# A change to a kernel

A Trainium2 kernel in Tile for eight cores. Each change is traced through the code before it is run; then its result is given, and at the end why.

## The reference

~~~python
import numpy as np
import jax
import jax.numpy as jnp
def _softmax(x, axis=-1):
    return jax.nn.softmax(x, axis=axis)
def _gelu(x):
    return jax.nn.gelu(x, approximate=True)
def _silu(x):
    return jax.nn.silu(x)
def _sigmoid(x):
    return jax.nn.sigmoid(x)
def _layernorm(x, axis=-1, eps=1e-05):
    m = jnp.mean(x, axis=axis, keepdims=True)
    v = jnp.var(x, axis=axis, keepdims=True)
    return (x - m) / jnp.sqrt(v + eps)
def _scatter_add(tgt, idx, src, axis=0):
    return tgt.at[idx].add(src)
def _segment_sum(src, seg, n):
    return jax.ops.segment_sum(src, seg, n)
kernel_name = 'mk_adj_resnorm_d2_adj_r2_97d3ad'
def setup_float32(seed: int=0):
    np.random.seed(seed)
    _w = jnp.asarray
    def _rec_inputs():
        import jax
        import jax.numpy as jnp
        _gk = jax.random.key(0)
        x = -0.001003 + 1 * jax.random.normal(jax.random.fold_in(_gk, 1), (4096, 128), jnp.float32)
        _a = jax.random.bernoulli(jax.random.fold_in(_gk, 2), 0.000976562, (4096, 4096))
        _a = jnp.logical_or(_a, jnp.swapaxes(_a, -1, -2))
        _a = jnp.logical_or(_a, jnp.eye(4096, dtype=bool))
        _af = _a.astype(jnp.float32)
        _af = _af * jax.random.uniform(jax.random.fold_in(_gk, 3), (4096, 4096), jnp.float32, 0.05, 0.999999)
        adj = _af
        return (x, adj)
    x, adj = _rec_inputs()
    def _L0_gnn_setup():
        import jax, jax.numpy as jnp
        import numpy as np
        N = 3072
        HID = 128
        T = 350
        DENSITY = 0.05
        key = jax.random.key(0)
        k1, k2, k3, k4, k5, k6 = jax.random.split(key, 6)
        h = jax.random.normal(k1, (N, HID), dtype=jnp.float32)
        a = jax.random.uniform(k2, (N, N), dtype=jnp.float32)
        mask = jax.random.uniform(k3, (N, N)) < DENSITY
        adj = jnp.where(mask, a, 0.0)
        simlar = jax.random.normal(k4, (N, N), dtype=jnp.float32)
        s = 1.0 / np.sqrt(HID)
        W_proj = jax.random.uniform(k5, (HID, HID), minval=-s, maxval=s, dtype=jnp.float32)
        b_proj = jnp.zeros((HID,), dtype=jnp.float32)
        W_gcn = jax.random.uniform(k6, (HID, HID), minval=-s, maxval=s, dtype=jnp.float32)
        b_gcn = jnp.zeros((HID,), dtype=jnp.float32)
        return {'h': h, 'adj': adj, 'simlar': simlar, 'W_proj': W_proj, 'b_proj': b_proj, 'W_gcn': W_gcn, 'b_gcn': b_gcn}
    _L0_gnn_all = _L0_gnn_setup()
    _L0_gnn_in = {k: v for k, v in _L0_gnn_all.items() if k in ('W_proj', 'b_proj', 'W_gcn', 'b_gcn')}
    del _L0_gnn_all
    def _L1_gnn_setup():
        import jax, jax.numpy as jnp
        import numpy as np
        N = 4096
        IN_F = 128
        OUT_F = 128
        key = jax.random.key(0)
        ks = jax.random.split(key, 7)
        feats = jax.random.normal(ks[0], (N, IN_F), dtype=jnp.float32)
        node_adj = jax.random.normal(ks[1], (N, N), dtype=jnp.float32)
        edge_adj = jax.random.normal(ks[2], (N, N), dtype=jnp.float32)
        node_weight = jax.random.normal(ks[3], (2 * IN_F, OUT_F), dtype=jnp.float32) * 0.05
        node_bias = jax.random.normal(ks[4], (OUT_F,), dtype=jnp.float32) * 0.05
        edge_weight = jax.random.normal(ks[5], (IN_F, OUT_F), dtype=jnp.float32) * 0.05
        edge_bias = jax.random.normal(ks[6], (OUT_F,), dtype=jnp.float32) * 0.05
        return {'feats': feats, 'node_adj': node_adj, 'edge_adj': edge_adj, 'node_weight': node_weight, 'node_bias': node_bias, 'edge_weight': edge_weight, 'edge_bias': edge_bias}
    _L1_gnn_all = _L1_gnn_setup()
    _L1_gnn_in = {k: v for k, v in _L1_gnn_all.items() if k in ('node_weight', 'node_bias', 'edge_weight', 'edge_bias')}
    del _L1_gnn_all
    return {'x': x, 'adj': adj, 'L0_gnn_W_proj': _L0_gnn_in['W_proj'], 'L0_gnn_b_proj': _L0_gnn_in['b_proj'], 'L0_gnn_W_gcn': _L0_gnn_in['W_gcn'], 'L0_gnn_b_gcn': _L0_gnn_in['b_gcn'], 'L1_gnn_node_weight': _L1_gnn_in['node_weight'], 'L1_gnn_node_bias': _L1_gnn_in['node_bias'], 'L1_gnn_edge_weight': _L1_gnn_in['edge_weight'], 'L1_gnn_edge_bias': _L1_gnn_in['edge_bias']}
def reference_float32(x, adj, L0_gnn_W_proj, L0_gnn_b_proj, L0_gnn_W_gcn, L0_gnn_b_gcn, L1_gnn_node_weight, L1_gnn_node_bias, L1_gnn_edge_weight, L1_gnn_edge_bias):
    import jax
    import jax.numpy as jnp
    def _L0_gnn_ref(h, adj, simlar, W_proj, b_proj, W_gcn, b_gcn):
        import jax, jax.numpy as jnp
        import numpy as np
        N = 3072
        HID = 128
        T = 350
        DENSITY = 0.05
        sim = jnp.tanh(adj * simlar)
        filt = sim * (adj > 0).astype(sim.dtype)
        vals, idx = jax.lax.top_k(filt, T)
        nnz = jnp.sum(filt != 0, axis=1)
        keep = jnp.arange(T)[None, :] < nnz[:, None]
        rows = jnp.arange(filt.shape[0])[:, None]
        new_adj = jnp.zeros_like(filt).at[rows, idx].set(jnp.where(keep, vals, 0.0))
        h2 = jnp.tanh(h @ W_proj + b_proj)
        feat = jax.nn.relu(new_adj @ (h2 @ W_gcn) + b_gcn)
        return feat
    def _L1_gnn_ref(feats, node_adj, edge_adj, node_weight, node_bias, edge_weight, edge_bias):
        import jax, jax.numpy as jnp
        import numpy as np
        N = 4096
        IN_F = 128
        OUT_F = 128
        pos = jnp.matmul((node_adj > 0).astype(feats.dtype), feats)
        neg = jnp.matmul((node_adj < 0).astype(feats.dtype), feats)
        node_support = jnp.concatenate([pos, neg], axis=1)
        node_output = jnp.matmul(node_support, node_weight)
        node_output = node_output + node_bias * jnp.diagonal(edge_adj)[:, None]
        edge_support = jnp.matmul(edge_adj, feats)
        edge_output = jnp.matmul(edge_support, edge_weight)
        edge_output = edge_output + edge_bias * jnp.diagonal(node_adj)[:, None]
        return node_output + edge_output
    x = _layernorm(x + _L0_gnn_ref(x, adj, adj, L0_gnn_W_proj, L0_gnn_b_proj, L0_gnn_W_gcn, L0_gnn_b_gcn), axis=-1)
    x = _layernorm(x + _L1_gnn_ref(x, adj, adj, L1_gnn_node_weight, L1_gnn_node_bias, L1_gnn_edge_weight, L1_gnn_edge_bias), axis=-1)
    return x
_drawn_inputs = setup_float32
def setup_float32(seed=0):
    import zlib
    import numpy as np
    out = dict(_drawn_inputs(seed))
    spreads = {'L0_gnn_b_proj': (0.0, 0.1), 'L0_gnn_b_gcn': (0.0, 0.1)}
    factors = {'L1_gnn_node_bias': 4.151, 'L1_gnn_edge_bias': 3.981}
    for name, (base, spread) in spreads.items():
        noise = np.random.default_rng([zlib.crc32(name.encode()), seed]).standard_normal(out[name].shape)
        drawn = base * np.exp(spread * noise) if base else spread * noise
        out[name] = jnp.asarray(drawn.astype(out[name].dtype))
    for name, factor in factors.items():
        out[name] = (out[name] * factor).astype(out[name].dtype)
    return out
def setup_inputs():
    return {k: jnp.asarray(v).astype(jnp.bfloat16) for k, v in setup_float32(0).items()}
def reference(**inputs):
    out = reference_float32(**{k: v.astype(jnp.float32) for k, v in inputs.items()})
    return jax.tree.map(lambda v: v.astype(jnp.bfloat16), out)
~~~

## The kernel

This version passes the check below. Lines that stand in the diff are not repeated here, as marked.

~~~python
import concourse.bass as bass
from concourse import mybir
from concourse.masks import make_identity
BF = mybir.dt.bfloat16
F32 = mybir.dt.float32
ALU = mybir.AluOpType
ACTF = mybir.ActivationFunctionType
ENG = mybir.EngineType
GROUPS = [list(range(8))]
EPS = 1e-5
TOP = 350
LIMIT = 350.0
def input_shard_spec():
    return {
        "adj": (("core_a", "core_b", "hbm"), None),
        "x": (("core_a", "core_b", "hbm"), None),
    }
def kernel(tc, ins, outs):
    nc = tc.nc
    adj, x, out = ins["adj"], ins["x"], outs[0]
    with (
        tc.sbuf_pool(name="big", bufs=1) as big,
        tc.sbuf_pool(name="const", bufs=1) as const,
        tc.sbuf_pool(name="work", bufs=2) as work,
        tc.psum_pool(name="pw", bufs=2) as pw,
    ):
        row = lambda v: v.rearrange("(a o) -> a o", a=1)
        at = [big.tile([128, 32, 256], BF, name=f"at{h}") for h in range(2)]
        pmt = [big.tile([128, 32 * 256 + 16 * h], BF, name=f"pm{h}") for h in range(2)]
        pm = [t[:, 0:8192].rearrange("p (k i) -> p k i", i=256) for t in pmt]
        nm = [big.tile([128, 32, 256], BF, name=f"nm{h}") for h in range(2)]
        nats = {0: big.tile([128, 4096], BF, name="nat0"), 1: big.tile([128, 4096], BF, name="nat1")}
        xT = const.tile([128, 512], BF, name="xT")
        h2T = const.tile([128, 512], BF, name="h2T")
        Gm = const.tile([128, 4, 128], BF, name="Gm")
        G = big.tile([128, 8, 4, 128], BF, name="G")
        S = [big.tile([128, 32, 128], BF, name=f"S{q}") for q in range(2)] * 2
        wp = const.tile([128, 128], BF, name="wp")
        wg = const.tile([128, 128], BF, name="wg")
        bp = const.tile([128, 1], BF, name="bp")
        wr = const.tile([128, 3, 128], BF, name="wr")
        wl = const.tile([128, 3, 128], BF, name="wl")
        wd = const.tile([128, 5, 128], BF, name="wd")
        bg = const.tile([128, 128], BF, name="bg")
        bne = const.tile([128, 128], BF, name="bne")
        bnc = const.tile([128, 128], BF, name="bnc")
# ... lines 47 to 58 stand in the diff
            nc.sync.dma_start_transpose(
                out=at[q // 2][:, lo:hi, (q % 2) * 128:(q % 2 + 1) * 128],
                in_=adj[q * 128:(q + 1) * 128, lo * 128:hi * 128])
        def load_n(q, g):
            nc.sync.dma_start(out=nats[q][:, g * 1024:(g + 1) * 1024], in_=adj[q * 128:(q + 1) * 128, g * 1024:(g + 1) * 1024])
        def ln_a(src):
            st = work.tile([128, 6], F32, name="st")
            mv = work.tile([128, 2], F32, name="mv", bufs=4)
            ve = work.tile([128, 1], F32, name="ve")
            rs = work.tile([128, 1], F32, name="rs", bufs=4)
            nc.vector.bn_stats(st[:], src)
            nc.vector.bn_aggr(mv[:], st[:])
            nc.vector.tensor_scalar(ve[:], mv[:, 1:2], EPS, None, ALU.add)
            nc.gpsimd.tensor_tensor(rs[:], ve[:], mhalf[:, 0:1], ALU.pow)
            return mv, rs
        def u_piece(q, g, eng=nc.vector):
            h, o = q // 2, (q % 2) * 128
            src = at[h][:, g * 8:g * 8 + 8, o:o + 128]
            r = work.tile([128, 8, 128], BF, name="r", bufs=3)
            u = work.tile([128, 8, 128], BF, name="u", bufs=4)
            nc.vector.tensor_scalar(r[:], src, 0.0, None, ALU.max)
            if eng is nc.scalar:
                nc.scalar.activation(u[:], r[:], ACTF.Square)
            else:
                eng.tensor_tensor(u[:], r[:], r[:], ALU.mult)
            return lambda: nc.scalar.activation(S[q][:, g * 8:g * 8 + 8, :], u[:], ACTF.Tanh)
        l0 = {}
        def l0_mm(q, g):
            if g == 0:
                l0[q] = pw.tile([128, 512], F32, name="ps")
                nc.tensor.matmul(l0[q][:, :128], ones[:], bg[:], start=True, stop=False)
            for k in range(g * 8, g * 8 + 8):
                nc.tensor.matmul(l0[q][:, :128], S[q][:, k, :], G[:, k // 4, k % 4, :], start=False, stop=(k == 31))
        def l0_ln_a(q):
            ps = l0[q]
            y = work.tile([128, 128], F32, name="y", bufs=4)
            nc.vector.scalar_tensor_tensor(y[:], ps[:, :128], 0.0, xo[:, q, :], ALU.max, ALU.add)
            mv, rs = ln_a(y[:])
            return q, y, mv, rs
# ... lines 98 to 104 stand in the diff
            if eng is nc.scalar:
                nc.scalar.activation(v(dst[h]), v(at[h]), ACTF.Sign)
            else:
                nc.vector.tensor_scalar(v(dst[h]), v(at[h]), 0.0, None, (ALU.is_gt, ALU.is_lt)[m - 1])
        def exchange(dst, src, pat):
            with tc.collective(replica_groups=GROUPS, shared_outs=[dst], sems=1) as cc:
                n = cc.remote_dma_broadcast_einops(dst, src, remote_sem=cc.sems[0], repeat=pat)
                cc.wait_inc(cc.sems[0], n, acquire=[dst])
        def enter(q):
            cm = tc.collective(replica_groups=GROUPS, shared_outs=[every[q][:]], sems=1)
            return cm, cm.__enter__()
        def leave(q, cm, cc):
            n = cc.remote_dma_broadcast_einops(every[q][:], xp[q][:], remote_sem=cc.sems[0], repeat="R p f -> S p R f")
            cc.wait_inc(cc.sems[0], n, acquire=[every[q][:]])
            cm.__exit__(None, None, None)
        def evac(eng, dst, src):
            if eng is nc.scalar:
                nc.scalar.copy(dst, src)
            else:
                nc.vector.tensor_copy(dst, src)
        with tc.manual_schedule(engines={ENG.PE, ENG.Pool, ENG.DVE, ENG.Activation, ENG.SP}):
            with tc.psum_pool(name="pa", bufs=1, reuse_waits="tile") as pa:
                acc = [[pa.tile([128, 256], F32, name=f"acc{m}0")] for m in range(3)]
                mats = [at, pm, nm]
                def l1_mm(e, m, h, last=3, lo=0, hi=256, rs=range(8)):
                    for r in rs:
                        nc.tensor.matmul(acc[m][h][:, lo:hi], every[e][:, r, :], mats[m][h][:, r * 4 + e, lo:hi],
# ... lines 132 to 137 stand in the diff
                make_identity(nc, ident[:])
                nc.gpsimd.dma_start(out=bp[:], in_=ins["L0_gnn_b_proj"].rearrange("(p a) -> p a", a=1))
# ... lines 140 to 154 stand in the diff
                        tp = pe.tile([128, 8, 128], BF, name="tp", bufs=3)
                        for k in range(8):
                            kk = g * 8 + k
                            nc.tensor.transpose(tp[:, k, :], nats[q][:, kk * 128:(kk + 1) * 128], ident[:])
                        tps[q, g] = tp
                    def ev(eng, q, g):
                        o = (q % 2) * 128
                        evac(eng, at[q // 2][:, g * 8:(g + 1) * 8, o:o + 128], tps[q, g][:])
                    V, A = nc.vector, nc.scalar
                    def keep_warm(n):
                        for g in range(n):
                            nc.tensor.matmul(acc[2][0][:, 0:128], ones[:], ones[:], start=True, stop=True)
                    keep_warm(21)
                    tp = pe.tile([128, 8, 128], BF, name="tp", bufs=3)
# ... lines 169 to 174 stand in the diff
                    tr(0, 0)
                    ev(V, 0, 0)
                    ps = pw.tile([128, 512], F32, name="ps")
                    for t in range(4):
                        nc.tensor.matmul(ps[:, t * 128:(t + 1) * 128], h2T[:, t * 128:(t + 1) * 128], wg[:], start=True, stop=True)
                    nc.scalar.copy(Gm[:].rearrange("p a b -> p (a b)"), ps[:])
                    exchange(G[:], Gm[:], "R p t o -> S p R t o")
                    tr(0, 1)
                    ev(A, 0, 1)
                    u_piece(0, 0)()
                    nc.vector.memset(nats[1][:, 1024:1025], 0.0)
                    for g in (1, 2, 3):
                        load_n(1, g)
                    tr(0, 2)
                    tr(0, 3)
                    ev(V, 0, 2)
# ... lines 191 to 207 stand in the diff
                    nw, ew = ins["L1_gnn_node_weight"], ins["L1_gnn_edge_weight"]
                    nc.sync.dma_start(out=wr[:, 0, :], in_=ew[:, :])
                    nc.sync.dma_start(out=wr[:, 1:3, :], in_=nw.rearrange("(s p) o -> p s o", s=2))
# ... lines 211 to 218 stand in the diff
                    l0_mm(0, 2)
                    l0_mm(0, 3)
                    tr(1, 1)
                    ln0 = l0_ln_a(0)
                    ev(V, 1, 1)
                    tr(1, 2)
                    tr(1, 3)
                    fin0 = l0_ln_b(ln0)
                    ev(A, 1, 2)
                    ev(A, 1, 3)
                    exchange(every[0][:], xp[0][:], "R p f -> S p R f")
                    load_t(2, 8, 32)
                    u_piece(1, 1)()
                    l0_mm(1, 0)
                    u_piece(1, 2)()
                    u_piece(1, 3)()
                    fin0()
                    mask(V, 1, 0, 0)
                    mask(V, 2, 0, 0)
                    u_piece(2, 0, nc.scalar)()
                    mask(V, 1, 0, 1)
                    l1_mm(0, 0, 0)
                    l0_mm(1, 1)
                    l0_mm(1, 2)
                    l1_mm(0, 1, 0, rs=range(0, 4))
                    l0_mm(1, 3)
                    ln1 = l0_ln_a(1)
                    l1_mm(0, 1, 0, rs=range(4, 8))
                    q2, q3 = (0, 128), (128, 256)
                    mask(V, 1, 1, 0, *q2)
                    fin1 = l0_ln_b(ln1)
                    exchange(every[1][:], xp[1][:], "R p f -> S p R f")
                    load_t(3)
                    l1_mm(0, 2, 0)
                with tc.psum_pool(name="pb", bufs=1, reuse_waits="tile") as pb:
# ... lines 254 to 277 stand in the diff
                    l0_mm(2, 0)
                    l1_mm(0, 2, 1, 3, *q2)
                    s22 = u_piece(2, 2, nc.gpsimd)
                    u_piece(2, 1)()
                    s22()
                    u_piece(2, 3)()
                    fin1()
                    mask(V, 2, 0, 1)
                    mask(V, 1, 1, 1, *q2)
                    l1_mm(1, 0, 0)
                    l1_mm(1, 1, 0)
                    for g in (1, 2, 3):
                        l0_mm(2, g)
                    l1_mm(1, 2, 0)
# ... lines 292 to 298 stand in the diff
                    mask(A, 2, 1, 0, *q3)
                    for m in range(3):
                        l1_mm(1, m, 1, 3, *q2)
                    fin2 = l0_ln_b(ln2)
                    leave(2, cm, cc)
                    s32 = u_piece(3, 2, nc.gpsimd)
                    u_piece(3, 0)()
                    u_piece(3, 1)()
                    s32()
                    u_piece(3, 3)()
                    mask(V, 1, 1, 0, *q3)
                    mask(V, 1, 1, 1, *q3)
                    fin2()
                    mask(V, 1, 0, 3)
                    mask(V, 2, 0, 3)
                    mask(A, 2, 1, 1, *q3)
                    for e in range(2):
                        l1_mm(e, 0, 1, 3, *q3)
                    l1_mm(0, 2, 1, 3, *q3)
                    l1_mm(2, 0, 0)
                    l1_mm(2, 1, 0)
                    l0_mm(3, 0)
                    l0_mm(3, 1)
                    l0_mm(3, 2)
                    l0_mm(3, 3)
                    cm, cc = enter(3)
                    ln3 = l0_ln_a(3)
                    l1_mm(2, 2, 0)
                    mask(V, 1, 1, 2)
                    fin3 = l0_ln_b(ln3)
                    leave(3, cm, cc)
                    for e in range(2):
                        l1_mm(e, 1, 1, 3, *q3)
                    l1_mm(1, 2, 1, 3, *q3)
                    l1_mm(2, 0, 1)
                    mask(A, 2, 1, 2)
                    mask(A, 2, 1, 3)
                    fin3()
                    mask(V, 1, 1, 3)
                    prep2()
                    allf = [const.tile([128, 8, 2, 128], BF, name=f"allf{h}") for h in range(2)]
                    nc.scalar.activation(warm[:], epst[:], ACTF.Sqrt)
                    xT3 = const.tile([128, 128], BF, name="xT3")
                    ym = const.tile([128, 128], BF, name="ym")
                    ya = const.tile([128, 8, 128], BF, name="ya")
                    flags = const.tile([1, 8, 2], BF, name="flags")
                    cnt = const.tile([1, 4], F32, name="cnt")
# ... lines 346 to 362 stand in the diff
                            if h not in accs:
                                accs[h] = work.tile([128, 3, 256], BF, name="accs")
# ... lines 365 to 375 stand in the diff
                                in_=allf[h][ps].rearrange("p r t f -> p r (t f)"))
# ... lines 377 to 403 stand in the diff
                                for u in range(2):
                                    sem, dst = cc.sems[1 + t * 2 + g * 2 + u], allf[1][lo:lo + n, :, u, :]
                                    inc = cc.remote_dma_broadcast_einops(dst, fin[g * 2 * n + u:(g + 1) * 2 * n:2, :], remote_sem=sem, repeat="R p f -> S p R f")
                                    cc.wait_inc(sem, inc, acquire=[dst])
                            for g in range(pieces):
                                store(queues[g % 2], 1, slice(t * 64 + g * n, t * 64 + g * n + n))
                        ps = pw.tile([128, 1024], BF, name="ps")
                        nc.tensor.transpose(ps[:, 0:128], xp[3][:], ident[:])
                        nc.vector.tensor_copy(xT3[:], ps[:, 0:128])
                        l1_mm(3, 1, 0)
                        l1_mm(3, 0, 0)
                        cp(V, 1, 0)
                        ps = pw.tile([128, 512], F32, name="ps")
                        nc.tensor.matmul(ps[:, 0:128], xT3[:], wd[:, 4, :], start=True, stop=True)
                        nc.vector.tensor_copy(ym[:], ps[:, 0:128])
                        inc = cc.remote_dma_broadcast_einops(ya[:], ym[:], remote_sem=cc.sems[9], repeat="R p f -> S p R f")
                        cc.wait_inc(cc.sems[9], inc, acquire=[ya[:]])
                        l1_mm(3, 2, 0)
                        bias(0, [pw.tile([128, 512], F32, name="ps") for t in range(2)])
                        cp(V, 0, 0)
                        cp(V, 2, 0)
                        count(0)
                        l1_mm(2, 1, 1, rs=range(0, 4))
                        for t in range(2):
                            for m in (1, 0, 2):
                                proj(0, t, m)
                        ln_out(cc, (nc.sync, nc.sync))
                        l1_mm(2, 1, 1, rs=range(4, 8))
                        l1_mm(2, 2, 1)
                        l1_mm(3, 1, 1)
                        cp(A, 1, 1)
                        count(1)
                        nc.vector.tensor_scalar(mine[:], cnt[:, 0:2], LIMIT, None, ALU.is_gt)
                        inc = cc.remote_dma_broadcast_einops(flags[:], mine[:], remote_sem=cc.sems[8], repeat="R p f -> S p R f")
                        cc.wait_inc(cc.sems[8], inc, acquire=[flags[:]])
                        l1_mm(3, 2, 1, 3, 0, 128)
                        cp(A, 2, 1)
                        l1_mm(3, 0, 1, 3, 0, 128)
                        cp(V, 0, 1, 0, 128)
                        cp(V, 0, 1, 128, 256)
                        bias(1, [acc[0][0], acc[1][0]])
                        for t in range(2):
                            for m in (1, 2):
                                proj(1, t, m, False)
                        proj(1, 0, 0, True)
                        tail = acc[2][0][:, 0:128]
# ... lines 450 to 464 stand in the diff
                        v8 = const.tile([128, 8], F32, name="v8")
                        nc.vector.memset(rem[:, 4096:4098], 2.0)
                        for q in range(4):
                            nc.gpsimd.dma_start(out=nats[0][:], in_=adj[q * 128:(q + 1) * 128, :])
                            nc.vector.tensor_scalar(rem[:, 0:4096], nats[0][:], 0.0, None, ALU.max)
                            nc.vector.tensor_tensor(rem[:, 0:4096], rem[:, 0:4096], nats[0][:], ALU.mult)
                            nc.scalar.activation(filt, rem[:, 0:4096], ACTF.Tanh)
                            nc.vector.tensor_copy(rem[:, 0:4096], filt)
                            nc.vector.memset(rem[:, 4096:4098], 2.0)
                            for i in range((TOP + 2) // 8):
                                nc.vector.max(v8[:], rem[:, 0:4098])
                                nc.vector.match_replace(rem[:, 0:4098], v8[:], rem[:, 0:4098], -1.0)
                            nc.vector.tensor_scalar(rem[:, 0:4096], rem[:, 0:4096], 0.0, None, ALU.max)
                            nc.vector.tensor_tensor(nats[1][:], filt, rem[:, 0:4096], ALU.subtract)
                            for g in range(4):
                                tp = pw.tile([128, 8, 128], BF, name="ps")
                                for k in range(8):
                                    kk = g * 8 + k
                                    nc.tensor.transpose(tp[:, k, :], nats[1][:, kk * 128:(kk + 1) * 128], ident[:])
                                nc.vector.tensor_copy(S[q][:, g * 8:(g + 1) * 8, :], tp[:])
                            for g in range(4):
                                l0_mm(q, g)
                            f = l0_ln_b(l0_ln_a(q))
                            f()
                            exchange(every[q][:], xp[q][:], "R p f -> S p R f")
                        for h in range(2):
                            for e in range(4):
                                mask(V, 1, h, e)
                        for h in range(2):
# ... lines 494 to 507 stand in the diff
                                else:
                                    ln_half(cc2, 0, (nc.gpsimd, nc.gpsimd), 1)
                                    ln_half(cc2, 1, (nc.gpsimd, nc.gpsimd), 2)
~~~

## The check

Each version is built for the chip and then run in the instruction-level simulator with its race detector on. The run must end, and the outputs must be finite and agree with the reference within bounds. A version can fail by a data race, a semaphore race, a deadlock, NaN or inf, wrong values, a read of memory that it has not written, or a refusal by the build. The simulator fills memory that was never written with NaN and refuses most reads of bytes that still belong to an earlier tile. Tile gives a tile its slot at its first write; tiles of one tag take their slots in the order in which the code first writes them, while other ready work may be reordered; a deadlock over slots is found when the kernel is built.

## Change 1, to the kernel above

~~~diff
--- before.py
+++ after.py
@@ -47,12 +47,12 @@
         diag = const.tile([128, 512], BF, name="diag")
         ones = const.tile([128, 128], BF, name="ones")
         ident = const.tile([128, 128], BF, name="ident")
-        sel = const.tile([128, 2, 2, 128], BF, name="sel")
+        db = const.tile([128, 512], BF, name="db")
         xo = const.tile([128, 4, 128], BF, name="xo")
         mhalf = const.tile([128, 4], F32, name="mhalf")
         epst = const.tile([128, 1], F32, name="epst")
         warm = const.tile([128, 1], F32, name="warm")
-        x1 = [const.tile([128, 128], BF, name=f"x1{q}") for q in range(4)]
+        xb = [const.tile([128, 128], BF, name=f"xb{q}") for q in range(4)]
         xp = [const.tile([128, 128], BF, name=f"xp{q}") for q in range(4)]
         every = [const.tile([128, 8, 128], BF, name=f"every{q}") for q in range(4)]
         def load_t(q, lo=0, hi=32):
@@ -98,7 +98,11 @@
         def l0_ln_b(a):
             q, y, mv, rs = a
             nc.vector.tensor_scalar(xp[q][:, 1:128], y[:, 1:128], mv[:, 0:1], rs[:], ALU.subtract, ALU.mult)
-            return lambda: nc.gpsimd.tensor_scalar(x1[q][:], y[:], mv[:, 0:1], rs[:], ALU.subtract, ALU.mult)
+            def fin():
+                x1 = work.tile([128, 128], F32, name="x1")
+                nc.gpsimd.tensor_scalar(x1[:], y[:], mv[:, 0:1], rs[:], ALU.subtract, ALU.mult)
+                nc.gpsimd.tensor_tensor(xb[q][:], x1[:], db[:, q * 128:(q + 1) * 128], ALU.add)
+            return fin
         def mask(eng, m, h, e, lo=0, hi=256):
             dst = (None, pm, nm)[m]
             v = lambda a: a[:].rearrange("p (r e) i -> p e r i", e=4)[:, e, :, lo:hi]
@@ -132,6 +136,7 @@
                                          start=(e == 0 and r == 0 and lo == 0), stop=(e == last and r == 7))
                 nc.vector.memset(ones[:], 1.0)
                 nc.vector.memset(epst[:], EPS)
+                nc.vector.memset(bne[:], 0.0)
                 nc.sync.dma_start(out=xo[:], in_=x[:, :].rearrange("(t p) f -> p t f", p=128))
                 nc.scalar.dma_start(out=wp[:], in_=ins["L0_gnn_W_proj"][:, :])
                 nc.sync.dma_start(out=wg[:], in_=ins["L0_gnn_W_gcn"][:, :])
@@ -140,15 +145,23 @@
                 for g in range(4):
                     load_n(0, g)
                 load_n(1, 0)
+                nc.scalar.dma_start(out=bne[0:1, :], in_=row(ins["L1_gnn_node_bias"]))
+                nc.scalar.dma_start(out=bne[1:2, :], in_=row(ins["L1_gnn_edge_bias"]))
                 nc.scalar.activation(warm[:], epst[:], ACTF.Tanh)
                 nc.vector.memset(bg[:], 0.0)
                 nc.vector.memset(mhalf[:], -0.5)
                 for q in range(4):
                     nc.vector.memset(xp[q][:], 1.0)
-                nc.vector.memset(bne[:], 0.0)
-                nc.vector.memset(sel[:], 0.0)
                 nc.vector.memset(diag[:], 0.0)
                 nc.gpsimd.dma_start(out=bg[0:1, :], in_=row(ins["L0_gnn_b_gcn"]))
+                pid = nc.sync.partition_id()
+                flat = adj[:, :].flatten()
+                body = flat[bass.ds(pid * 512, 511 * 4097)].rearrange("(a b) -> a b", b=4097)[:, 0:1].rearrange("a b -> b a")
+                last = flat[bass.ds(pid * 512 + 511 * 4097, 1)].rearrange("(a b) -> a b", b=1)
+                with nc.allow_non_contiguous_dma(reason="diagonal"):
+                    for r in range(2):
+                        nc.sync.dma_start(out=diag[r:r + 1, 0:511], in_=body)
+                        nc.sync.dma_start(out=diag[r:r + 1, 511:512], in_=last)
                 with tc.psum_pool(name="pe", bufs=1, reuse_waits="tile") as pe:
                     tps = {}
                     def tr(q, g):
@@ -169,6 +182,9 @@
                     for t in range(4):
                         nc.tensor.transpose(tp[:, t, :], xo[:, t, :], ident[:])
                     nc.vector.tensor_copy(xT[:], tp[:, 0:4, :].rearrange("p a b -> p (a b)"))
+                    wmb = const.tile([128, 1], F32, name="wmb")
+                    nc.vector.tensor_reduce(wmb[:], bne[:], op=ALU.add, axis=mybir.AxisListType.X)
+                    nc.vector.scalar_tensor_tensor(bnc[:], wmb[:].broadcast_to([128, 128]), -1.0 / 128, bne[:], ALU.mult, ALU.add)
                     ps = pw.tile([128, 512], F32, name="ps")
                     nc.tensor.matmul(ps[:], wp[:], xT[:], start=True, stop=True)
                     nc.scalar.activation(h2T[:], ps[:], ACTF.Tanh, bias=bp[:])
@@ -191,17 +207,12 @@
                     ev(A, 0, 3)
                     u_piece(0, 1)()
                     u_piece(0, 2)()
-                    nc.vector.memset(diag[0:2, 0:1], 0.0)
-                    pid = nc.gpsimd.partition_id()
-                    flat = adj[:, :].flatten()
-                    body = flat[bass.ds(pid * 512, 511 * 4097)].rearrange("(a b) -> a b", b=4097)[:, 0:1].rearrange("a b -> b a")
-                    last = flat[bass.ds(pid * 512 + 511 * 4097, 1)].rearrange("(a b) -> a b", b=1)
-                    with nc.allow_non_contiguous_dma(reason="diagonal"):
-                        for r in range(2):
-                            nc.gpsimd.dma_start(out=diag[r:r + 1, 0:511], in_=body)
-                            nc.gpsimd.dma_start(out=diag[r:r + 1, 511:512], in_=last)
                     tr(1, 0)
                     u_piece(0, 3)()
+                    ps = pw.tile([128, 512], F32, name="ps")
+                    for q in range(4):
+                        nc.tensor.matmul(ps[:, q * 128:(q + 1) * 128], diag[:, q * 128:(q + 1) * 128], bnc[:], start=True, stop=True)
+                    nc.scalar.copy(db[:], ps[:])
                     ev(V, 1, 0)
                     u_piece(1, 0)()
                     load_t(2, 0, 8)
@@ -211,8 +222,6 @@
                     nc.sync.dma_start(out=wl[:, 0, :], in_=ew[0:1, :].partition_broadcast(128))
                     for s in range(2):
                         nc.sync.dma_start(out=wl[:, 1 + s, :], in_=nw[s * 128:s * 128 + 1, :].partition_broadcast(128))
-                    nc.sync.dma_start(out=bne[0:1, :], in_=row(ins["L1_gnn_node_bias"]))
-                    nc.sync.dma_start(out=bne[1:2, :], in_=row(ins["L1_gnn_edge_bias"]))
                     keep_warm(10)
                     l0_mm(0, 0)
                     l0_mm(0, 1)
@@ -254,24 +263,18 @@
                     for m in range(3):
                         acc[m].append(pb.tile([128, 256], F32, name=f"acc{m}1"))
                     wm = const.tile([128, 4], F32, name="wm")
-                    wf = const.tile([128, 4, 128], F32, name="wf")
+                    wf = const.tile([128, 3, 128], F32, name="wf")
                     def center(dst, src, n):
                         nc.vector.tensor_reduce(wm[:, 0:n], src, op=ALU.add, axis=mybir.AxisListType.X)
                         for m in range(n):
                             nc.vector.scalar_tensor_tensor(dst[:, m, :], wm[:, m:m + 1].broadcast_to([128, 128]), -1.0 / 128, src[:, m, :], ALU.mult, ALU.add)
-                    def prep0():
-                        for s in range(2):
-                            for t in range(2):
-                                nc.vector.tensor_copy(sel[:, s, t, s * 64:(s + 1) * 64], ident[:].rearrange("p (c u) -> p u c", u=2)[:, t, :])
                     def prep1():
                         nc.vector.tensor_tensor(wf[:, 0:3, :], wr[:], wl[:], ALU.subtract)
-                        nc.vector.tensor_copy(wf[:, 3, :], bne[:])
                     def prep2():
-                        center(wf, wf, 4)
+                        center(wf, wf, 3)
                         nc.vector.tensor_copy(wd[:, 0:3, :], wf[:, 0:3, :])
                         nc.vector.tensor_tensor(wd[:, 3, :], wf[:, 1, :], wf[:, 2, :], ALU.add)
                         nc.vector.tensor_scalar(wd[:, 4, :], wf[:, 2, :], -1.0, None, ALU.mult)
-                        nc.vector.tensor_copy(bnc[:], wf[:, 3, :])
                     mask(A, 2, 1, 0, *q2)
                     for m in range(2):
                         l1_mm(0, m, 1, 3, *q2)
@@ -292,7 +295,6 @@
                     mask(A, 2, 1, 1, *q2)
                     mask(V, 1, 0, 2)
                     mask(V, 2, 0, 2)
-                    prep0()
                     ln2 = l0_ln_a(2)
                     cm, cc = enter(2)
                     prep1()
@@ -346,17 +348,12 @@
                     mine = const.tile([1, 2], BF, name="mine")
                     flag = const.tile([1, 1], mybir.dt.int32, name="flag")
                     ops, accs = {}, {}
-                    with tc.collective(replica_groups=GROUPS, shared_outs=[a[:] for a in (*allf, flags, ya)], sems=4 + 6) as cc:
+                    with tc.collective(replica_groups=GROUPS, shared_outs=[a[:] for a in (*allf, flags, ya)], sems=6 + 6) as cc:
                         def bias(h, banks):
                             for t in range(2):
-                                ops[h, t] = ps = banks[t][:, 0:128]
-                                if h == 1:
-                                    nc.tensor.matmul(ps, diag[:, 256 + t * 128:384 + t * 128], bnc[:], start=True, stop=False)
-                                    nc.tensor.matmul(ps, ident[:], x1[2 + t][:], start=False, stop=False)
-                                    continue
-                                nc.tensor.matmul(ps, diag[:, 0:256].rearrange("p (c u) -> p u c", u=2)[:, t, :], bnc[:], start=True, stop=False)
-                                for s in range(2):
-                                    nc.tensor.matmul(ps, sel[:, s, t, :], x1[s][:], start=False, stop=False)
+                                ops[h, t] = banks[t][:, 0:128]
+                            if h == 1:
+                                nc.tensor.matmul(ops[1, 1], ident[:], xb[3][:], start=True, stop=False)
                         def count(h):
                             nc.vector.tensor_reduce(cnt[:, h:h + 1], acc[1][h][0:1, :], op=ALU.max, axis=mybir.AxisListType.X)
                         def cp(eng, m, h, lo=0, hi=256):
@@ -365,11 +362,8 @@
                             evac(eng, accs[h][:, m, lo:hi], acc[m][h][:, lo:hi])
                         def proj(h, t, m, stop=None):
                             w = m if h == 0 or m == 0 else m + 2
-                            if h == 0:
-                                a = accs[0][:, m, :].rearrange("p (c u) -> p u c", u=2)[:, t, :]
-                            else:
-                                a = accs[1][:, m, t * 128:(t + 1) * 128]
-                            nc.tensor.matmul(ops[h, t], a, wd[:, w, :], start=False, stop=(m == 2) if stop is None else stop)
+                            a = accs[h][:, m, t * 128:(t + 1) * 128]
+                            nc.tensor.matmul(ops[h, t], a, wd[:, w, :], start=(m == 1 and (h, t) != (1, 1)), stop=(m == 2) if stop is None else stop)
                         def store(eng, h, ps):
                             eng.dma_start(
                                 out=out[:, :].rearrange("(r h p t) f -> h p r (t f)", r=8, h=2, t=2)[h, ps],
@@ -377,27 +371,40 @@
                         def ln_out(cc, queues):
                             fin = work.tile([128, 2, 128], BF, name="fin")
                             sq = work.tile([128, 2, 128], BF, name="sq")
+                            yf = work.tile([128, 2, 128], F32, name="yf")
                             rs = work.tile([128, 2], F32, name="rs2")
                             for t in range(2):
-                                nc.scalar.activation(sq[:, t, :], ops[0, t], ACTF.Square, accum_out=rs[:, t:t + 1])
+                                nc.vector.tensor_tensor(yf[:, t, :], ops[0, t], xb[t][:], ALU.add)
+                                nc.scalar.activation(sq[:, t, :], yf[:, t, :], ACTF.Square, accum_out=rs[:, t:t + 1])
                             nc.scalar.activation(rs[:], rs[:], ACTF.Sqrt, bias=epst[:], scale=1.0 / 128)
                             nc.vector.reciprocal(rs[:], rs[:])
-                            nc.vector.tensor_scalar(fin[:, 0, :], ops[0, 0], rs[:, 0:1], None, ALU.mult)
-                            nc.scalar.activation(fin[:, 1, :], ops[0, 1], ACTF.Copy, scale=rs[:, 1:2])
-                            for g in range(2):
-                                ps, sem = slice(g * 64, g * 64 + 64), cc.sems[7 * g]
-                                inc = cc.remote_dma_broadcast_einops(allf[0][ps], fin[ps], remote_sem=sem, repeat="R p t f -> S p R t f")
-                                cc.wait_inc(sem, inc, acquire=[allf[0][ps]])
+                            nc.vector.tensor_scalar(fin[:, 0, :], yf[:, 0, :], rs[:, 0:1], None, ALU.mult)
+                            nc.scalar.activation(fin[:, 1, :], yf[:, 1, :], ACTF.Copy, scale=rs[:, 1:2])
+                            for c in range(2):
+                                for u in range(2):
+                                    sem, dst = cc.sems[(0, 7, 10, 11)[c * 2 + u]], allf[0][c * 64:c * 64 + 64, :, u, :]
+                                    inc = cc.remote_dma_broadcast_einops(dst, fin[u:128:2, c, :], remote_sem=sem, repeat="R p f -> S p R f")
+                                    cc.wait_inc(sem, inc, acquire=[dst])
                             for g in range(2):
                                 store(queues[g], 0, slice(g * 64, g * 64 + 64))
-                        def ln_half(cc, t, queues, pieces):
+                        def ln_half(cc, t, queues, pieces, mid=None):
                             fin = work.tile([128, 128], BF, name="finh")
                             sq = work.tile([128, 128], BF, name="sqh")
                             rs = work.tile([128, 1], F32, name="rsh")
-                            nc.scalar.activation(sq[:], ops[1, t], ACTF.Square, accum_out=rs[:])
+                            src = ops[1, t]
+                            if t == 0:
+                                yf = work.tile([128, 128], F32, name="yh")
+                                nc.vector.tensor_tensor(yf[:], src, xb[2][:], ALU.add)
+                                src = yf[:]
+                            if mid:
+                                mid()
+                            nc.scalar.activation(sq[:], src, ACTF.Square, accum_out=rs[:])
                             nc.scalar.activation(rs[:], rs[:], ACTF.Sqrt, bias=epst[:], scale=1.0 / 128)
                             nc.vector.reciprocal(rs[:], rs[:])
-                            nc.vector.tensor_scalar(fin[:], ops[1, t], rs[:], None, ALU.mult)
+                            if t == 0:
+                                nc.vector.tensor_scalar(fin[:], src, rs[:], None, ALU.mult)
+                            else:
+                                nc.scalar.activation(fin[:], src, ACTF.Copy, scale=rs[:])
                             n = 64 // pieces
                             for g in range(pieces):
                                 lo = t * 64 + g * n
@@ -450,15 +457,14 @@
                         for r in range(8):
                             nc.tensor.matmul(tail, every[3][:, r, :], mats[0][1][:, r * 4 + 3, 128:256], start=(r == 0), stop=(r == 7))
                         tails = const.tile([128, 128], BF, name="tails")
-                        ln_half(cc, 0, (nc.sync, nc.scalar), 1)
-                        nc.scalar.copy(tails[:], tail)
+                        ln_half(cc, 0, (nc.sync, nc.scalar), 1, lambda: nc.vector.tensor_copy(tails[:], tail))
                         proj(1, 1, 0, False)
                         for r in range(8):
                             nc.tensor.matmul(ops[1, 1], mats[2][1][:, r * 4 + 3, 128:256], ya[:, r, :], start=False, stop=False)
                         nc.tensor.matmul(ops[1, 1], tails[:], wd[:, 0, :], start=False, stop=True)
-                        ln_half(cc, 1, (nc.sync, nc.scalar), 2)
                         nc.vector.tensor_reduce(cnt[:, 2:3], flags[:].rearrange("p r f -> p (r f)"), op=ALU.max, axis=mybir.AxisListType.X)
                         nc.vector.tensor_copy(flag[:], cnt[:, 2:3])
+                        ln_half(cc, 1, (nc.sync, nc.scalar), 2)
                     over = nc.values_load(flag[0:1, 0:1], min_val=0, max_val=1)
                     with tc.If(over != 0, preferred_fallthrough_block=False):
                         filt, rem = pmt[0][:].bitcast(F32), pmt[1][:].bitcast(F32)
@@ -494,14 +500,14 @@
                             for m in range(3):
                                 for e in range(4):
                                     l1_mm(e, m, h)
-                        with tc.collective(replica_groups=GROUPS, shared_outs=[a[:] for a in allf], sems=2 + 6) as cc2:
+                        with tc.collective(replica_groups=GROUPS, shared_outs=[a[:] for a in allf], sems=6 + 6) as cc2:
                             for h in range(2):
                                 accs[h] = work.tile([128, 3, 256], BF, name="accs")
                                 for m in range(3):
                                     cp(V, m, h)
                                 bias(h, [pw.tile([128, 512], F32, name="ps") for t in range(2)])
                                 for t in range(2):
-                                    for m in range(3):
+                                    for m in (1, 0, 2):
                                         proj(h, t, m)
                                 if h == 0:
                                     ln_out(cc2, (nc.gpsimd, nc.gpsimd))
~~~

### Trace

1. The hunks in order.
   - Tiles: `sel` goes and `db` [128,512] BF comes; `x1[q]` becomes `xb[q]`.
   - `l0_ln_b` returns `fin`, with work tag `x1` (F32) and a second Pool op that adds `db`.
   - `bne` is zeroed early and loaded on the Activation queue. The diagonal loads move from Pool to SP.
   - `wmb` and `bnc` are computed on DVE after `xT`.
   - The Pool diagonal block goes. Four matmuls fill a `ps` tile, which is copied to `db`. The old `bne` loads go.
   - `wf` has 3 planes, and `prep0` and its call go.
   - Collectives take 12 semaphores. `bias`, `proj`, `ln_out` and `ln_half` are rewritten.
   - `tails` is copied on DVE through `mid`. The flag reduction precedes the last `ln_half`. The fallback runs m in (1, 0, 2).

2. Old names. `x1[...]` was read only in `bias`, and `sel` only in `prep0` and `bias`; all of those lines are replaced. `wf[:, 3, :]` was written in `prep1` and read in `prep2`; both are removed, and `center(wf, wf, 3)` matches three planes. `wd` planes 0 to 4 are all still written. No reference dangles.

3. Is `bne` complete before `bnc`? `nc.vector.memset(bne[:], 0.0)` precedes both Activation DMAs, and `tensor_reduce(wmb[:], bne[:])` follows them in code. Tile records both overlaps and places the waits. `wmb` is F32, so the sum is not rounded to bf16. Rows 2 to 127 are zero, hence their mean and their `bnc` rows are zero. `bnc` is now written before the `db` matmuls, its only remaining readers.

4. Diagonal loads. `memset(diag[:], 0.0)` precedes the loads. Removing `memset(diag[0:2, 0:1], 0.0)` takes away a wait on DVE, but the full memset still orders the DMAs. Highest index for pid 7: 7·512 + 511·4097 = 3584 + 2093567 = 2097151, the last of 512·4096 elements. `body` gives 511 two-byte runs. The Trainium skill puts a non-contiguous last dim at one descriptor per element, and the HWDGE limit at 65,535 per engine; 511 is far below. There is no cast or accumulate, so SP is allowed. `pid` is also taken on SP, the engine that issues.

5. The `db` matmuls. For each q, `diag[:, q*128:(q+1)*128]` is the stationary operand and `bnc` the moving one, so row i gets d[i]·(bnc[0]+bnc[1]). Four outputs of 512 B fill one 2 KiB bank. Does each `start=True` destroy the previous columns? It clears status bits and not data, and every group is a single matmul, so the columns survive.

6. The pool `pw`, tag `ps`, two slots. First writes run: h2 tile slot 0, G tile slot 1, `db` tile slot 0, `l0[0]` slot 1, `l0[1]` slot 0. The `db` tile needs the `h2T` activation, already earlier on ACT. `l0[1]` at `l0_mm(1, 0)` needs `nc.scalar.copy(db[:], ps[:])`, which sits after the tanh of `u_piece(0, 3)`. That tanh needs only the evacuation `ev(A, 0, 3)` and DVE work placed before it. PE reaches the `db` matmuls after `tr(1, 0)`, and the SP loads they need stand well before. No cycle appears.

7. `fin` on Pool. It reads `y`, `mv`, `rs`, each with 4 buffers for q = 0..3, so a late call keeps no later q waiting for a slot. `x1` has two buffers, written and read only by Pool. `db` is in SBUF, so Pool touches no PSUM. Each Q7 core reads only its own partitions, and Tile adds the dependency anyway. Output is bf16; the extra rounding of the sum is of the size of the final bf16 rounding.

8. `ln_out` row order. Output row in half 0 is 2p+u. Now chunk c holds natural rows 128c+j. Row 128c+j has u = j mod 2 and p = 64c + floor(j/2). The source `fin[u:128:2, c, :]` has 64 rows j = u+2k, and the destination `allf[0][c*64:c*64+64, :, u, :]` puts k at 64c+k. For c=1, u=1, k=63: j = 127, p = 127, row 255. Shapes [64,128] and [64,8,128] match the form that `ln_half` already sends. The swap from interleaved to natural rows is matched in `proj`, which now takes `accs[h][:, m, t*128:(t+1)*128]`, and in `xb[t]`.

9. Semaphores. `ln_out` uses 0, 7, 10, 11. `ln_half` t=0 uses 1, 2; t=1 with two pieces uses 3, 4, 5, 6. Flags use 8 and `ya` 9. That is twelve distinct indices, and 6+6 are allotted. `cc2` takes the same ten data indices out of twelve. Within each collective no semaphore serves two transfers.

10. Accumulation groups. Half 0: m runs 1, 0, 2; `start` is true at m=1, stop at m=2. Half 1, t=0: `proj(1,0,1)` starts, m=2 adds, `proj(1, 0, 0, True)` stops. Half 1, t=1: `bias` starts with `ident` and `xb[3]`, all projections have `start=False`, and `tails` stops it. The two groups lie in `acc[0][0]` and `acc[1][0]`, different banks, so neither start clears the other. `xb[2]` is added in `ln_half` for t=0 and `xb[3]` only in PSUM, so each residual enters once.

11. Fallback. `bias(1, ...)` writes the second `ps` tile first and `proj(1,0,1)` the first tile later. Does that reversed first-write order starve a slot? Both half 0 tiles are released by the `yf` adds in `ln_out`, which do not depend on half 1; two slots serve two tiles in either order.

12. `mid`. The `tail` matmuls are issued before `ln_half(cc, 0, ...)`. DVE runs the `yf` add on `acc[0][0]`, then copies `tail` from `acc[2][0]`; neither waits on the later `proj(1, 1, 0, False)`, which writes `acc[1][0]`. The copy still precedes the PE read of `tails`. `ln_half` t=1 reads PSUM twice on ACT, with `scale=rs[:]` written by DVE's reciprocal; Tile orders it.

13. Flags earlier on DVE. The `flags` transfer and its wait precede `ln_half(cc, 0, ...)` in code, and every core sends them before reading. No core's `flags` send depends on another's last `ln_half`, so moving the reduction cannot close a cycle.

14. Operands and space. `yf` takes one PSUM and one SBUF input, which the Vector engine allows. New work tags add 2048 + 1024 + 1024 B; `db` replaces `sel` at 1024 B each; `wf` shrinks by 512. Growth is about 3.5 KiB on a total near 200,000 B, against roughly 212,992 usable.

15. Weighing. No fault was found. The riskiest access is the strided broadcast from `fin` into `allf[0]`, closed by the destination `allf[0][c * 64:c * 64 + 64, :, u, :]` with its own semaphore. The register-addressed diagonal load on SP comes next. A pass is forecast.

Verdict before the run: it passes the check (chance of passing: 86 in 100).

### Result

The version passed the check.

## Why change 1 passed

A near version gave wrong values:

~~~text
AssertionError: relative error 7.390668e-02 > 2e-2
assert 0.0739066777641246 < 0.02
~~~

From that version to this one:

~~~diff
--- before.py
+++ after.py
@@ -137,4 +137,5 @@
                 nc.vector.memset(ones[:], 1.0)
                 nc.vector.memset(epst[:], EPS)
+                nc.vector.memset(bne[:], 0.0)
                 nc.sync.dma_start(out=xo[:], in_=x[:, :].rearrange("(t p) f -> p t f", p=128))
                 nc.scalar.dma_start(out=wp[:], in_=ins["L0_gnn_W_proj"][:, :])
@@ -152,5 +153,4 @@
                 for q in range(4):
                     nc.vector.memset(xp[q][:], 1.0)
-                nc.vector.memset(bne[:], 0.0)
                 nc.vector.memset(diag[:], 0.0)
                 nc.gpsimd.dma_start(out=bg[0:1, :], in_=row(ins["L0_gnn_b_gcn"]))
@@ -388,5 +388,5 @@
                             for g in range(2):
                                 store(queues[g], 0, slice(g * 64, g * 64 + 64))
-                        def ln_half(cc, t, queues, pieces):
+                        def ln_half(cc, t, queues, pieces, mid=None):
                             fin = work.tile([128, 128], BF, name="finh")
                             sq = work.tile([128, 128], BF, name="sqh")
@@ -397,4 +397,6 @@
                                 nc.vector.tensor_tensor(yf[:], src, xb[2][:], ALU.add)
                                 src = yf[:]
+                            if mid:
+                                mid()
                             nc.scalar.activation(sq[:], src, ACTF.Square, accum_out=rs[:])
                             nc.scalar.activation(rs[:], rs[:], ACTF.Sqrt, bias=epst[:], scale=1.0 / 128)
@@ -456,6 +458,5 @@
                             nc.tensor.matmul(tail, every[3][:, r, :], mats[0][1][:, r * 4 + 3, 128:256], start=(r == 0), stop=(r == 7))
                         tails = const.tile([128, 128], BF, name="tails")
-                        ln_half(cc, 0, (nc.sync, nc.scalar), 1)
-                        nc.scalar.copy(tails[:], tail)
+                        ln_half(cc, 0, (nc.sync, nc.scalar), 1, lambda: nc.vector.tensor_copy(tails[:], tail))
                         proj(1, 1, 0, False)
                         for r in range(8):
~~~

The change could most easily have broken at the biases. `bne` is now loaded early on the Activation queue, and `nc.vector.memset(bne[:], 0.0)` must come before those loads in code, because Tile orders overlapping writes by the order in which the code traces them. Here the memset stands right after that of `epst`, ahead of both `nc.scalar.dma_start(out=bne[...` lines. `tensor_reduce(wmb[:], bne[:], ...)` therefore sees both bias rows.

The near version kept the memset after the `xp[q]` memsets, which is after the loads. Tile ordered the zeroing behind the DMAs, so no race was reported. `wmb`, `bnc` and then `db` became zero, and `fin` added nothing to `xb[q]`. Both terms of bias times diagonal vanished for all 512 rows of each core, giving finite values and `relative error 7.390668e-02 > 2e-2`.

The rule is Tile's, which orders overlapping accesses as the code traces them: the last traced write before a read is the value read. The remaining edits move the `tails` copy from ACT to DVE and place it earlier. Both forms copy `tail` before the matmul that reads `tails`, so that move likely bears on timing alone. No run with only the memset moved is shown.

On a chip. No chip run of this version is shown, and a pass in the simulator leaves that open.

The trace in hindsight. The forecast was right. Step 3 decided it: the memset precedes both Activation DMAs, and the reduction follows them. That is the very order the near version lacked.

Recounted: 7·512 + 511·4097 = 2097151, the last of 2097152 elements; ten data semaphores plus 8 and 9 make the twelve allotted; 2048 + 1024 + 1024 − 512 = 3584 B of growth, to which `wmb`, left out of step 14, adds 4 B before padding. Step 2 slips in a detail: `prep0` wrote `sel` and did not read it, and the memset of `sel`, also removed, goes unnamed there.

Step 15 named the strided broadcast as the riskiest access; the near run shows that the bias order was the place that broke. The pass settles the row order, the `db` bank and the accumulation groups in the simulator, on the path that the inputs take. Step 14's total near 200,000 B is an estimate.

To carry over. When a load is moved earlier, check that the memset clearing the same tile still stands before it in code. Tile keeps the traced order of overlapping writes, so a later memset erases the load and no race is reported.
